# A change to a kernel

A Trainium2 kernel in raw Bass. Each change is traced through the code before it is run; then its result is given, and at the end why.

## The inputs

From the reference program:

~~~python
kernel_name = 'mk_gps_d1_gnn_r8_0aa927'
~~~

The reference program's inputs, by name, type and shape:

~~~text
x: float32 [6250, 256]
src: int32 [200000]
dst: int32 [200000]
L0_gnn_W: float32 [256, 256]
L0_gnn_attn_fc: float32 [4, 128]
L0_gnn_ln_gamma: float32 [256]
L0_gnn_ln_beta: float32 [256]
L0_gnn_ffn_w: float32 [256, 256]
L0_gnn_ffn_b: float32 [256]
L0_mix_Wqkv: float32 [768, 256]
L0_mix_bqkv: float32 [768]
L0_mix_Wproj: float32 [256, 256]
L0_mix_bproj: float32 [256]
L0_mix_temperature: float32 [1, 8, 1, 1]
L0_ffn_gamma: float32 [256]
L0_ffn_beta: float32 [256]
L0_ffn_Wr: float32 [256, 8]
L0_ffn_br: float32 [8]
L0_ffn_W1: float32 [8, 256, 512]
L0_ffn_b1: float32 [8, 512]
L0_ffn_W2: float32 [8, 512, 256]
L0_ffn_b2: float32 [8, 256]
~~~

## The kernel

This version passes the check below. Parts that the changes do not touch are left out, as marked.

~~~python
import math
from contextlib import ExitStack
import numpy as np
import concourse.bass as bass
from concourse import mybir
F32 = mybir.dt.float32
I32 = mybir.dt.int32
BF16 = mybir.dt.bfloat16
ALU = mybir.AluOpType
ACT = mybir.ActivationFunctionType
AX = mybir.AxisListType
P = 128
N = 6250
C = 256
E = 200000
NT = -(-N // P)
NP = NT * P
LAST = N - (NT - 1) * P
GH, GD = 4, 64
TW = C + GH
MH, MD = 8, 32
V1 = MD + 1
XD = MD + MD // 2
PAIRS = MH // 2
KVW = 2 * XD + 2 * V1
MAIN = MD // 2 * MD
TAIL = MD // 2 + MD + 1
FCH = MAIN // P
HEAD2 = 64
XE, HID = 8, 512
GT = 7
NG = NT // GT
TOK = GT * P
SEQ = 11
KEYS = 1 << SEQ
LEVELS = SEQ + 7
ROWBITS = 13
KEYTOP = 0x08000000
PADKEY = KEYTOP | ((1 << ROWBITS) - 1) << ROWBITS
EP = 125
EF = E // EP
U = 4
GE = U * P
NGR = -(-E // GE)
STEPS = -(-(NGR + NT - 1) // 4) * 4
LAPS = STEPS // 4
AGT = STEPS - NGR + 1
PLAN = 512
BIG = float(2.0 ** 100)
ROOM = 30800
SWAP1, SWAP2 = 32, 38
LATE = 5
LN_EPS = 1e-5
SCALE = float(MD) ** 0.25
# ... lines 55 to 57 left out
class At:
    def __init__(self, lap, slot, per):
        self.lap, self.slot, self.per = lap, slot, per
    @property
    def n(self):
        return self.lap * self.per + self.slot
    def __add__(self, d):
        s = self.slot + d
        return At(self.lap + s // self.per, s % self.per, self.per)
    def fixed(self):
        return isinstance(self.lap, int)
    def inside(self, end):
        return not self.fixed() or self.n < end
    def after(self, n):
        return not self.fixed() or self.n >= n
class Order:
    def __init__(self, engine, sem, idle=None):
        self.engine, self.sem, self.idle, self.count = engine, sem, idle, 0
    def mark(self, instruction):
        instruction.then_inc(self.sem, 1)
        self.count = self.count + 1
    def settle(self, alone=True):
        self.engine.wait_ge(self.sem, self.count)
        if self.idle is not None and alone:
            self.engine.sem_inc(self.idle, 1)
    def then(self, instruction, alone=True):
        self.mark(instruction)
        self.settle(alone)
    def laps(self, lap, base, per):
        self.count = base + lap * per
def build(nc, t):
    ctx = ExitStack()
    with ctx:
        _build(nc, t, ctx)
def _build(nc, t, ctx):
    def sb(name, shape, dt=F32):
        return ctx.enter_context(nc.sbuf_tensor(name, shape, dt))
    def sem(name):
        return ctx.enter_context(nc.semaphore(name))
    def over(ap, pattern, offset=0):
        return bass.AP(ap.tensor, ap.offset + offset, [list(ap.ap[0])] + [list(x) for x in pattern])
    table = nc.dram_tensor("table", [NP, TW], F32).ap()
    q_dram = nc.dram_tensor("q_dram", [NP, MH * XD], F32).ap()
    kv_dram = nc.dram_tensor("kv_dram", [NP, PAIRS, KVW], F32).ap()
    mix_dram = nc.dram_tensor("mix_dram", [NP, C], F32).ap()
    sorted_dram = nc.dram_tensor("sorted_dram", [P * KEYS // GE, GE], I32).ap()
    ident = sb("ident", [P, P])
    agg = sb("agg", [P, AGT, TW])
    sd_tab = sb("sd_tab", [P, NT, 2 * GH])
    row_tab = sb("row_tab", [P, NT, 2 * GH])
# ... lines 108 to 111 left out
    OHT = sb("OHT", [P, 4, U, P], BF16)
# ... lines 113 to 128 left out
    def carve(*shape, at=None):
# ... lines 130 to 139 left out
        elif len(shape) == 4:
            v = v.rearrange("p (a b c d) -> p a b c d", a=shape[0], b=shape[1], c=shape[2])
        return v
    key = [carve(KEYS), carve(KEYS)]
    flip = carve(8)
# ... lines 145 to 159 left out
    kvs = carve(2, PAIRS, KVW)
    whs = carve(2, TW)
    small = carve(2, 48)
    half = carve(2 * MH)
# ... lines 164 to 171 left out
    G = carve(4, U, TW)
    Gw = carve(2, U, TW)
    OH = carve(4, U, P)
    eb = carve(2, 3, U * GH)
    feat = carve(2, 2, MAIN)
    feat_tail = carve(2, 2, HEAD2)
# ... lines 178 to 220 left out
    pbank = [ctx.enter_context(nc.psum_tensor(f"bank{i}", [P, 512], F32)) for i in range(8)]
# ... lines 222 to 259 left out
    oht_copied = sem("oht_copied")
    s_made = sem("s_made")
    z_done = sem("z_done")
    w_done = sem("w_done")
    gw_done = sem("gw_done")
    agg_made = sem("agg_made")
    agg_added = sem("agg_added")
    unit_loaded = [sem(f"unit_loaded{i}") for i in range(4)]
    feat_done = sem("feat_done")
# ... lines 269 to 287 left out
    s_w4 = sem("s_w4")
    s_wb = sem("s_wb")
    s_w4e = sem("s_w4e")
    g_loaded = sem("g_loaded")
    x4_loaded = sem("x4_loaded")
    var_ready = sem("var_ready")
    rstd_ready = sem("rstd_ready")
    tr_ready = sem("tr_ready")
    tr_made = sem("tr_made")
    tr_copied = sem("tr_copied")
    ff_made = sem("ff_made")
    ff_copied = sem("ff_copied")
    logt_made = sem("logt_made")
    log_copied = sem("log_copied")
    log_made = sem("log_made")
    rexp_ask = sem("rexp_ask")
    rexp_done = sem("rexp_done")
    eps_ask = sem("eps_ask")
    eps_done = sem("eps_done")
    h_made = sem("h_made")
    h_copied = sem("h_copied")
    ye_made = sem("ye_made")
    ye_done = sem("ye_done")
    out_ready = sem("out_ready")
    out_stored = sem("out_stored")
    out_last = sem("out_last")
    x4_ask = sem("x4_ask")
    kv_parts = sem("kv_parts")
    wfull_ready = sem("wfull_ready")
    wt_made = sem("wt_made")
    wt_copied = sem("wt_copied")
    b2_made = sem("b2_made")
    b2_done = sem("b2_done")
    KL = -(-NT // 4)
    LAPS_K = PAIRS * KL
    assert NT % 4 == 1 and LAPS_K + NT < LAPS - 1
    def alone(engine, s, value):
        engine.wait_ge(s, value)
        engine.sem_inc(idle, 1)
    block = ctx.enter_context(nc.Block())
    @block.sync
    def _(sp):
        sp.wait_ge(s_vconst, 1)
        sp.dma_start(key[0][0:EP, 0:EF].bitcast(I32), t["src"].rearrange("(p f) -> p f", p=EP)).then_inc(s_edges_in, 16)
        sp.dma_start(key[1][0:EP, 0:EF].bitcast(I32), t["dst"].rearrange("(p f) -> p f", p=EP)).then_inc(s_edges_in, 16)
        def store_tile(a):
            rows = bass.ds(a.n * P, P)
            sp.wait_ge(proj_copied, a.n + 1)
            sp.dma_start(table[rows, :], whs[:, a.slot, :]).then_inc(st_out[a.slot], 16)
            sp.wait_ge(qkn_done, a.n + 1)
            sp.dma_start(q_dram[rows, :], qs[:, a.slot, :]).then_inc(st_out[a.slot], 16)
            sp.dma_start(kv_dram[rows, :, :], kvs[:, a.slot, :, :]).then_inc(st_out[a.slot], 16)
        def stores(first, end):
            with sp.Fori(first // 2, end // 2) as i:
                store_tile(At(i, 0, 2))
                store_tile(At(i, 1, 2))
        swaps = [0]
        def swap(bit):
            swaps[0] += 1
            sp.wait_ge(s_swap_ask, swaps[0])
            w = 32 << (bit - 5)
            for p0 in range(0, P, 2 * w):
                sp.dma_start(key[1][p0:p0 + w, :], key[0][p0 + w:p0 + 2 * w, :]).then_inc(s_swap, 16)
                sp.dma_start(key[1][p0 + w:p0 + 2 * w, :], key[0][p0:p0 + w, :]).then_inc(s_swap, 16)
        store_tile(At(0, 0, 2))
        store_tile(At(0, 1, 2))
        stores(2, SWAP1)
        swap(5)
        stores(SWAP1, SWAP2)
        swap(6)
        swap(5)
        stores(SWAP2, NT - 1)
        store_tile(At(NT // 2, 0, 2))
        sp.wait_ge(s_sorted, 1)
        sp.dma_start(sorted_dram.rearrange("(p g) e -> p (g e)", p=P), key[0][:, :].bitcast(I32)).then_inc(s_sorted_out, 16)
        sp.wait_ge(s_sorted_out, 16)
        sp.dma_start(firsts[0:1, :].bitcast(I32), sorted_dram[0:NGR, 0:1].rearrange("g e -> e g"), allow_slow_non_contiguous=True).then_inc(s_firsts, 16)
        for i in range(2):
            sp.wait_ge(st_out[i], 48 * ((NT + 1 - i) // 2))
        sp.wait_ge(s_plan, 1)
        sp.dma_start(w_proj[:, :, :], t["WprojT"].rearrange("(c p) n -> p c n", p=P)).then_inc(s_w3, 16)
        def load_k(pair, j, s):
            if isinstance(j, int) and j == 0:
                if pair:
                    sp.wait_ge(kv_parts, NT * pair)
            else:
                sp.wait_ge(kv_parts, NT * pair + 4 * j + s - 3)
            sp.dma_start(unit_in[:, s, :], kv_dram[bass.ds((4 * j + s) * P, P), pair, :]).then_inc(unit_loaded[s], 16)
        def load_q(q, s):
            if isinstance(q, int) and q == 0:
                sp.wait_ge(kv_parts, NT * PAIRS)
            else:
                sp.wait_ge(feat_done, 3 * (NT * PAIRS + 4 * q + s - 3))
            sp.dma_start(unit_in[:, s, 0:2 * XD], q_dram[bass.ds(q * P, P), s * 2 * XD:(s + 1) * 2 * XD]).then_inc(unit_loaded[s], 16)
        def store_mix(q):
            sp.wait_ge(mix_copied, q + 1)
            sp.dma_start(mix_dram[bass.ds(q * P, P), :], mixo[:, :]).then_inc(mix_stored, 16)
# ... lines 385 to 413 left out
        def loads(a):
            g = a.n
            rows = bass.ds(g * TOK, TOK)
            if a.after(1):
                sp.wait_ge(b2_done, GT * g)
            sp.dma_start(gb[:, :, :], table[rows, 0:C].rearrange("(a p) n -> p a n", p=P)).then_inc(g_loaded, 16)
# ... lines 420 to 433 left out
        def store_out(a):
            sp.wait_ge(out_ready, a.n + 1)
            sp.dma_start(t["out"][bass.ds(a.n * TOK, TOK), :].rearrange("(a p) n -> p a n", p=P), ga[a.slot][:, :, :]).then_inc(out_stored, 16)
# ... lines 437 to 447 left out
    def _(pool):
# ... lines 449 to 490 left out
        for h in range(GH):
            for part, col in ((1, h), (0, GH + h)):
                pool.dma_start(a_blk[GD * (h % 2):GD * (h % 2) + GD, h // 2, col:col + 1],
                               t["attn_fc"][h, part * GD:(part + 1) * GD].rearrange("(n a) -> n a", a=1), allow_slow_non_contiguous=True).then_inc(s_w, 16)
                n += 1
        pool.wait_ge(s_w, 16 * n)
        o.then(pool.tensor_scalar(fac[:, 0:MH], fac[:, 0:MH], SCALE * SCALE, None, ALU.mult))
        o.then(pool.memset(fac[:, MH:2 * MH], SCALE))
        def normalise_x(a):
            s = a.slot
            v = small[:, s, :]
            alone(pool, stats_done, a.n + 1)
            o.then(pool.tensor_scalar(v[:, 2:3], v[:, 1:2], 1.0 / C, LN_EPS, ALU.mult, ALU.add), alone=False)
            o.then(pool.tensor_tensor(v[:, 3:4], v[:, 2:3], half[:, 0:1], ALU.pow))
            if a.after(2):
                alone(pool, xt_made, a.n - 1)
            pool.tensor_scalar(xn[:, s, :], xb[:, s, :], v[:, 0:1], v[:, 3:4], ALU.add, ALU.mult).then_inc(xn_done, 1)
        def normalise_qk(a):
            s = a.slot
# ... lines 510 to 513 left out
            while w > 1:
                o.then(pool.tensor_tensor(q3[:, :, 0:w], q3[:, :, 0:w], q3[:, :, w:2 * w], ALU.add), alone=False)
                w //= 2
            r = v[:, 16:32]
            o.then(pool.tensor_tensor(r, q3[:, :, 0], q3[:, :, 1], ALU.add))
            o.mark(pool.tensor_scalar(r[:, 0:MH], r[:, 0:MH], SCALE * SCALE, 1e-24, ALU.mult, ALU.max))
            o.mark(pool.tensor_scalar(r[:, MH:2 * MH], r[:, MH:2 * MH], 1e-24, None, ALU.max))
            o.settle()
            o.then(pool.tensor_tensor(v[:, 32:48], r, half[:, :], ALU.pow), alone=False)
            o.then(pool.tensor_tensor(r, v[:, 32:48], fac[:, :], ALU.mult), alone=False)
            if a.after(2):
                pool.wait_ge(st_out[s], 48 * (a.lap))
            rb = r.unsqueeze(2).to_broadcast([P, 2 * MH, MD])
            q2 = qs[:, s, :].rearrange("p (h d) -> p h d", d=XD)
            k2 = over(kvs[:, s, 0, :], [[KVW, PAIRS], [XD, 2], [1, MD]])
# ... lines 529 to 539 left out
        def tile1(a):
            if a.inside(NT - 2):
                normalise_x(a + 2)
            normalise_qk(a)
        PER = 15
# ... lines 545 to 566 left out
        def take_index(k):
            if k.after(4):
                alone(pool, gathered[k.slot], 16 * U * k.lap)
            pool.tensor_copy(ixbuf[:, k.slot, :].bitcast(I32), col_step[:, bass.ds(k.n, 1), :].rearrange("p a u -> p (a u)")).then_inc(idx_ready, 1)
        def gather(k):
            if (k + 1).inside(STEPS):
                take_index(k + 1)
            if k.after(4):
                pool.wait_ge(gw_done, k.n - 3)
            alone(pool, idx_ready, k.n + 1)
            for u in range(U):
                pool.indirect_dma_start(G[:, k.slot, u, :], None, table,
                                        bass.IndirectOffsetOnAxis(ap=ixbuf[:, k.slot, u:u + 1].bitcast(I32), axis=0)
                                        ).then_inc(gathered[k.slot], 16)
# ... lines 581 to 596 left out
    def _(act):
# ... lines 598 to 600 left out
        def load_x(a):
            if a.after(2):
                act.wait_ge(xn_done, a.n - 1)
            if a.fixed() and a.n == NT - 1:
                act.dma_start(xb[0:LAST, a.slot, :], t["x"][(NT - 1) * P:N, :]).then_inc(x_loaded[a.slot], 16)
            else:
                act.dma_start(xb[:, a.slot, :], t["x"][bass.ds(a.n * P, P), :]).then_inc(x_loaded[a.slot], 16)
        def stats(a):
            s = a.slot
            act.wait_ge(x_loaded[s], 16 * (a.lap + 1))
            if a.after(2):
                act.wait_ge(xn_done, a.n - 1)
            o.then(act.activation(junk[:, 0, :], xb[:, s, :], ACT.Copy, scale=-1.0 / C, accum_out=small[:, s, 0:1]))
            act.activation(junk[:, 1, :], xb[:, s, :], ACT.Square, bias=small[:, s, 0:1],
                           accum_out=small[:, s, 1:2]).then_inc(stats_done, 1)
            act.wait_ge(stats_done, a.n + 1)
        def copy_xt(a):
            s = a.slot
            act.wait_ge(xt_made, a.n + 1)
            if a.after(2):
                act.wait_ge(proj_made, a.n - 1)
            act.activation(xnT[:, s, :, :].rearrange("p c n -> p (c n)"), pbank[0 + s][:, 0:2 * P], ACT.Copy).then_inc(xt_copied, 1)
        def copy_proj(a):
            s = a.slot
            act.wait_ge(proj_made, a.n + 1)
            if a.after(2):
                act.wait_ge(qkn_done, a.n - 1)
                act.wait_ge(st_out[s], 48 * a.lap)
            o.mark(act.activation(qk[:, s, :], pbank[2 + s][:, :], ACT.Copy))
            o.mark(act.activation(sq[:, s, :], pbank[2 + s][:, :], ACT.Square))
            o.mark(act.activation(kvs[:, s, :, 2 * XD:KVW], pbank[4 + s][:, 0:MH * V1].rearrange("p (a e) -> p a e", a=PAIRS), ACT.Copy))
            o.mark(act.activation(whs[:, s, :], pbank[6 + s][:, 0:TW], ACT.Copy))
            o.mark(act.activation(sd_tab[:, bass.ds(a.n, 1), :].rearrange("p a n -> p (a n)"), pbank[6 + s][:, C:WIDTH1], ACT.Copy))
            o.settle()
            act.sem_inc(proj_copied, 1)
        def tile1(a):
            if a.inside(NT - 3):
                load_x(a + 3)
            if a.inside(NT - 2):
                stats(a + 2)
            if a.inside(NT - 1):
                copy_xt(a + 1)
            copy_proj(a)
        PER = 6
        act.wait_ge(s_const, 2)
        load_x(At(0, 0, 2))
        load_x(At(0, 1, 2))
        stats(At(0, 0, 2))
        stats(At(0, 1, 2))
        load_x(At(1, 0, 2))
        copy_xt(At(0, 0, 2))
        tile1(At(0, 0, 2))
        tile1(At(0, 1, 2))
        base = o.count
        with act.Fori(1, NT // 2 - 2) as i:
            o.laps(i - 1, base, 2 * PER)
            tile1(At(i, 0, 2))
            tile1(At(i, 1, 2))
        o.count = base + 2 * PER * (NT // 2 - 3)
        for n in range(NT - 5, NT):
            tile1(At(n // 2, n % 2, 2))
        act.wait_ge(s_plan, 1)
        act.wait_ge(s_rowtab, 1)
        def copy_oht(k):
            s = k.slot
            if k.after(4):
                act.wait_ge(s_made, k.n - 3)
            i = act.value_load(istep[0:1, bass.ds(k.n, 1)], min_val=0, max_val=AGT - 1)
            o.mark(act.activation(rowt[:, s, :], row_pl[:, bass.ds(i, 1), :, :].rearrange("p a b n -> p (a b n)"), ACT.Copy))
            act.wait_ge(oht_made, k.n + 1)
            o.mark(act.activation(OHT[:, s, :, :].rearrange("p u n -> p (u n)"), pbank[0][:, :], ACT.Copy))
            o.settle()
            act.sem_inc(oht_copied, 1)
        def exps(k):
            act.wait_ge(z_done, k.n + 1)
            if k.after(2):
                act.wait_ge(agg_made, k.n - 1)
            act.activation(Gw[:, k.slot % 2, :, C:TW], eb[:, k.slot % 2, 2, :].rearrange("p (u h) -> p u h", u=U), ACT.Exp).then_inc(w_done, 1)
        def lap(i, mode="", q=None):
            for s in range(4):
                k = At(i, s, 4)
                if (k + 2).inside(STEPS):
                    copy_oht(k + 2)
                if mode == "q" and s == 0 and not (isinstance(q, int) and q == 0):
                    copy_yst(q - 1)
                if (k + 1).inside(STEPS):
                    exps(k + 1)
                if mode == "q":
                    q_part(q, s)
        def copy_yt():
            act.activation(yT[:, :, :].rearrange("p c n -> p (c n)"), pbank[6][:, 0:2 * P], ACT.Copy).then_inc(yt_copied, 1)
        def copy_yst(q):
            act.wait_ge(y_made, 4 * q + 4)
            for p0 in (0, 64):
                o.mark(act.activation(ysT[p0:p0 + V1, :], pbank[7][p0:p0 + V1, :], ACT.Copy))
            o.settle()
            act.sem_inc(yst_copied, 1)
        def copy_mix(q):
            act.wait_ge(mix_made, q + 1)
            if not isinstance(q, int) or q > 0:
                act.wait_ge(mix_stored, 16 * q)
            act.activation(mixo[:, :], pbank[6][:, 0:C], ACT.Copy).then_inc(mix_copied, 1)
        def q_part(q, s):
            first = isinstance(q, int) and q == 0
            for j in range(3):
                n = 12 * q + 3 * s + j
                act.wait_ge(ft_made, n + 1)
                if j == 0 and (not first or s >= 2):
                    act.wait_ge(y_made, 4 * q + s - 1)
                lo, w = 4 * j, min(4, 2 * FCH + 1 - 4 * j)
                act.activation(featT[:, s % 2, lo:lo + w, :].rearrange("p c n -> p (c n)"),
                               pbank[3 + j][:, 0:w * P], ACT.Copy).then_inc(ft_copied, 1)
            if not first and s == 2:
                act.wait_ge(yt_made, q)
                copy_yt()
            if not first and s == 3:
                copy_mix(q - 1)
        copy_oht(At(0, 0, 4))
        copy_oht(At(0, 1, 4))
        exps(At(0, 0, 4))
        PER = 8
        for pair in range(PAIRS):
            l0 = pair * KL
            lap(l0)
            base = o.count
            with act.Fori(l0 + 1, l0 + KL - 1) as i:
                o.laps(i - (l0 + 1), base, PER)
                lap(i)
            o.count = base + PER * (KL - 2)
            lap(l0 + KL - 1)
            act.wait_ge(kv_parts, NT * (pair + 1))
            if pair:
                act.wait_ge(kvc_made, 2 * pair)
            o.mark(act.activation(kvT[:, 0:512], pbank[5][:, :], ACT.Copy))
            for p0 in (MAIN, MAIN + HEAD2):
                o.mark(act.activation(kvT[:, p0:p0 + HEAD2], pbank[6][:, 0:HEAD2], ACT.Copy))
            o.settle()
            act.sem_inc(kvt_copied, 1)
        lap(LAPS_K, "q", 0)
        base = o.count
        with act.Fori(LAPS_K + 1, LAPS_K + NT) as i:
            o.laps(i - (LAPS_K + 1), base, PER + 2)
            lap(i, "q", i - LAPS_K)
        o.count = base + (PER + 2) * (NT - 1)
        copy_yst(NT - 1)
        act.wait_ge(yt_made, NT)
        copy_yt()
        copy_mix(NT - 1)
        base = o.count
        with act.Fori(LAPS_K + NT, LAPS - 1) as i:
            o.laps(i - (LAPS_K + NT), base, PER)
            lap(i)
        o.count = base + PER * (LAPS - 1 - LAPS_K - NT)
        lap(LAPS - 1)
        act.wait_ge(w_done, STEPS)
        act.sem_inc(s_act3_end, 1)
        act.wait_ge(s_w4, 16 * S4_LOADS)
        def copy_transposed(a, ph):
            for j in range(4):
                act.wait_ge(tr_made, (2 * a.n + ph) * 4 + j + 1)
                for c in range(2):
                    w = min(2, GT - 2 * j)
                    o.mark(act.activation(xT[a.slot][:, c, 2 * j * P:(2 * j + w) * P], pbank[j % 2][:, c * 2 * P:(c * 2 + w) * P], ACT.Copy))
                o.settle()
                act.sem_inc(tr_copied, 1)
        def prepare(a, part):
            if part == 0:
                act.wait_ge(eps_ask, a.n + 1)
                act.activation(den[:, :, :], den[:, :, :], ACT.Exp).then_inc(eps_done, 1)
            if part == 2:
                copy_transposed(a, 0)
            if part == 5:
                copy_transposed(a, 1)
        def copy_logits(a):
            act.wait_ge(logt_made, a.n + 1)
            flat = wT[0:XE, :, :].rearrange("p a n -> p (a n)")
            for hf in range(2):
                o.mark(act.activation(flat[:, hf * (TOK // 2):(hf + 1) * (TOK // 2)], pbank[hf][0:XE, 0:TOK // 2], ACT.Identity, bias=br[0:XE, 0:1]))
            o.settle()
            act.sem_inc(log_copied, 1)
        def exp_router(a):
            act.wait_ge(rexp_ask, a.n + 1)
            act.activation(rt[:, 7, :, 0], rt[:, 7, :, 0], ACT.Exp).then_inc(rexp_done, 1)
        def experts(a, ahead=True):
            for e in range(XE):
                if ahead:
                    prepare(a + 1, e)
                for c in range(4):
                    for hf in range(2):
                        n = (a.n * XE + e) * 8 + 2 * c + hf
                        act.wait_ge(h_made, n + 1)
                        if c == 0 and hf == 0 and (e or a.after(1)):
                            act.wait_ge(ye_made, (a.n * XE + e) * GT)
                        act.activation(hT[:, c, hf * (TOK // 2):(hf + 1) * (TOK // 2)], pbank[4 + (2 * c + hf) % 2][:, 0:TOK // 2],
# ... lines 795 to 813 left out
    def _(dve):
# ... lines 815 to 822 left out
        for j in range(7):
            o.then(dve.tensor_scalar(flipi[:, 0:1], flip[:, 0:1].bitcast(I32), j, 1, ALU.logical_shift_right, ALU.bitwise_and))
            o.then(dve.tensor_copy(pc[:, 10:11], flipi[:, 0:1]))
            o.then(dve.tensor_scalar(pc[:, 1 + j:2 + j], pc[:, 10:11], -2.0, 1.0, ALU.mult, ALU.add))
        o.mark(dve.memset(pc[:, 8:9], 1.0))
        o.settle()
# ... lines 829 to 852 left out
        def swap32():
            nonlocal cur
            o.then(dve.transpose(key[1 - cur][:, :], key[cur][:, :]))
            cur = 1 - cur
# ... lines 857 to 894 left out
        o.then(dve.tensor_copy(firsts[0:1, :], junk2[0:1, :].bitcast(I32)))
        o.then(dve.tensor_tensor(firsts[0:1, :], firsts[0:1, :], start_b[0:1, :], ALU.add))
        o.then(dve.memset(firsts[0:1, 0:1], 0.0))
        dve.sem_inc(s_firsts_b, 1)
        dve.wait_ge(s_firsts_b, 2)
        o.then(dve.tensor_copy(start_b[:, :], pbank[0][:, 0:NGR]))
        for b in range(4):
            o.then(dve.tensor_scalar(junk2[:, :], start_b[:, :], dsp[:, b:b + 1], None, ALU.is_le, ALU.add, accum_out=pc[:, b:b + 1]))
        o.then(dve.tensor_scalar(pc[:, 0:4], pc[:, 0:4], -1.0, None, ALU.add))
        o.mark(dve.tensor_copy(pidx[:, :], pc[:, 0:4]))
        o.then(dve.tensor_tensor(pc[:, 4:8], dsp[:, 0:4], pc[:, 0:4], ALU.subtract))
# ... lines 906 to 937 left out
        o.mark(dve.tensor_copy(row_tab[:, :, 0:GH], sd_tab[:, :, GH:2 * GH]))
        o.then(dve.tensor_tensor(sh, sd_tab[:, :, GH:2 * GH], dmax[:].unsqueeze(1).to_broadcast([P, NT, GH]), ALU.add))
        o.then(dve.scalar_tensor_tensor(sh, sh, 0.2, sh, ALU.mult, ALU.max))
        o.then(dve.memset(row_pl[:, :, :, :], 0.0))
# ... lines 942 to 952 left out
        o.mark(dve.memset(zero_b[:], 0.0))
        neg3 = neg_big[:, :].rearrange("p (u n) -> p u n", u=U)
        o.mark(dve.memset(neg3[:, :, 0:GH], -BIG))
        o.mark(dve.memset(neg3[:, :, GH:2 * GH], 0.0))
        dve.wait_ge(qkn_done, NT)
        for i in range(2):
            dve.wait_ge(st_out[i], 48 * ((NT + 1 - i) // 2))
        o.then(dve.memset(coef[:, 0:1], 1.0 / N))
        o.mark(dve.memset(coef[0:MD, 0:1], 0.5 / N))
        h = MD // 2
        for p0 in (0, HEAD2):
            o.mark(dve.memset(coef[p0 + MD:p0 + HEAD2, 1:2], SCALE ** 4 / N))
            o.mark(dve.memset(coef[p0:p0 + MD, 1:2], SCALE ** 2 / N))
            o.settle()
            o.mark(dve.memset(coef[p0 + MD:p0 + MD + h, 1:2], SCALE ** 2 / N))
            o.mark(dve.memset(coef[p0:p0 + h, 1:2], 1.0 / N))
        o.then(dve.memset(feat_tail[:, :, :, :], 0.0))
        o.mark(dve.memset(feat_tail[:, :, :, TAIL - 1:TAIL], 1.0))
        o.mark(dve.memset(kv_tail[:, :, :], 0.0))
        o.mark(dve.memset(ysT[:, :], 0.0))
        o.mark(dve.memset(zmax[:], -3e38))
        o.mark(dve.memset(agg[:], 0.0))
        o.settle()
        dve.sem_inc(s_plan, 1)
        dve.sem_inc(s_rowtab, 1)
        def one_hot(k):
            s = k.slot
            if k.after(4):
                dve.wait_ge(agg_made, k.n - 3)
            dve.tensor_tensor(OH[:, s, :, :], iota_f[:].unsqueeze(1).to_broadcast([P, U, P]),
                              row_step[:, bass.ds(k.n, 1), :].rearrange("p a u -> p (a u)").unsqueeze(2).to_broadcast([P, U, P]),
                              ALU.is_equal).then_inc(oh_done, 1)
        def scores(k):
            s, h = k.slot, k.slot % 2
            ps = pbank[1 + h][:, 512 - 8 * U:512].rearrange("p (u n) -> p u n", u=U)
            z, lk, e = (eb[:, h, j, :].rearrange("p (u n) -> p u n", u=U) for j in range(3))
            dve.wait_ge(s_made, k.n + 1)
            dve.wait_ge(gathered[s], 16 * U * (k.lap + 1))
            if k.after(2):
                dve.wait_ge(w_done, k.n - 1)
            o.then(dve.tensor_tensor(z, ps[:, :, 0:GH], G[:, s, :, C:TW], ALU.add))
            o.then(dve.scalar_tensor_tensor(lk, z, 0.2, z, ALU.mult, ALU.max))
            o.mark(dve.tensor_tensor(zmax[:], zmax[:], lk, ALU.max))
            dve.tensor_tensor(e, lk, ps[:, :, GH:2 * GH], ALU.subtract).then_inc(z_done, 1)
        def weigh(k):
            s, h = k.slot, k.slot % 2
            dve.wait_ge(w_done, k.n + 1)
            over_h = Gw[:, h, :, C:TW].unsqueeze(3).to_broadcast([P, U, GH, GD])
            dve.tensor_tensor(Gw[:, h, :, 0:C].rearrange("p u (h d) -> p u h d", h=GH),
                              G[:, s, :, 0:C].rearrange("p u (h d) -> p u h d", h=GH), over_h, ALU.mult).then_inc(gw_done, 1)
        def row_tile(k):
            return dve.value_load(istep[0:1, bass.ds(k.n, 1)], min_val=0, max_val=AGT - 1)
        def add(k, i):
            dve.wait_ge(agg_made, k.n + 1)
            if k.after(1):
                alone(dve, agg_added, k.n)
            row = agg[:, bass.ds(i, 1), :].rearrange("p a n -> p (a n)")
            dve.tensor_tensor(row, row, pbank[1 + k.slot % 2][:, 0:TW], ALU.add).then_inc(agg_added, 1)
        def features(unit, s, loads, used):
            dve.wait_ge(unit_loaded[s], 16 * loads)
            used()
            f, ft = feat[:, s % 2, :, :], feat_tail[:, s % 2, :, :]
            x = unit_in[:, s, :]
            h = MD // 2
            dve.tensor_tensor(f.rearrange("p h (d i) -> p h d i", i=MD), over(x, [[XD, 2], [0, h], [1, MD]]),
                              over(x, [[XD, 2], [1, h], [1, MD]]), ALU.mult).then_inc(feat_done, 1)
            dve.tensor_tensor(ft[:, :, 0:h], over(x, [[XD, 2], [1, h]]), over(x, [[XD, 2], [1, h]], h), ALU.mult).then_inc(feat_done, 1)
            dve.tensor_copy(ft[:, :, h:h + MD], over(x, [[XD, 2], [1, MD]])).then_inc(feat_done, 1)
        def k_features(pair, j, s):
            def used():
                if isinstance(j, int) and j == 0 and s < 2:
                    if pair:
                        dve.wait_ge(kv_parts, NT * pair)
                else:
                    dve.wait_ge(kv_parts, NT * pair + 4 * j + s - 1)
            per_pair = KL if s == 0 else KL - 1
            features(NT * pair + 4 * j + s, s, per_pair * pair + j + 1, used)
        def q_features(q, s):
            def used():
                if isinstance(q, int) and q == 0 and s < 2:
                    dve.wait_ge(kv_parts, NT * PAIRS)
                else:
                    dve.wait_ge(ft_made, 3 * (4 * q + s - 1))
            per_pair = KL if s == 0 else KL - 1
            features(NT * PAIRS + 4 * q + s, s, per_pair * PAIRS + q + 1, used)
        def normalise_y(q):
            dve.wait_ge(untr_made, q + 1)
            y3 = over(pbank[6][:, :], [[64, MH], [1, V1]])
            o.then(dve.reciprocal(yrec[:, :], y3[:, :, 0]))
            if not isinstance(q, int) or q > 0:
                dve.wait_ge(yt_made, q)
            o.then(dve.tensor_tensor(ysb[:, :].rearrange("p (h d) -> p h d", h=MH), y3[:, :, 1:V1],
                                     yrec[:, :].unsqueeze(2).to_broadcast([P, MH, MD]), ALU.mult))
            dve.sem_inc(y_done, 1)
        def lap(i, extra=None):
            for s in range(4):
                k = At(i, s, 4)
                weigh(k)
                if k.after(1):
                    tile = row_tile(k + -1)
                if extra is not None:
                    extra(s)
                if (k + 1).inside(STEPS):
                    scores(k + 1)
                if k.after(1):
                    add(k + -1, tile)
                if (k + 3).inside(STEPS):
                    one_hot(k + 3)
        def q_extra(q):
            def extra(s):
                q_features(q, s)
                if s == 1 and not (isinstance(q, int) and q == 0):
                    normalise_y(q - 1)
            return extra
        one_hot(At(0, 0, 4))
        one_hot(At(0, 1, 4))
        one_hot(At(0, 2, 4))
        scores(At(0, 0, 4))
        STEP = 3
        for pair in range(PAIRS):
            l0 = pair * KL
            lap(l0, lambda s: k_features(pair, 0, s))
            base = o.count
            per = 4 * STEP
            with dve.Fori(1, KL - 1) as j:
                o.laps(j - 1, base, per)
                lap(j + l0, lambda s: k_features(pair, j, s))
            o.count = base + per * (KL - 2)
            lap(l0 + KL - 1, lambda s: k_features(pair, KL - 1, s) if s == 0 else None)
            for half_ in range(2):
                dve.wait_ge(kvc_made, 2 * pair + half_ + 1)
                if half_ == 0:
                    for c in range(FCH):
                        src = over(pbank[7][:, :], [[HEAD2, 2], [1, V1]], c * P)
                        o.mark(dve.tensor_scalar(kvm[:, 2 * pair:2 * pair + 2, c, :], src, coef[:, 0:1] if c == 0 else 1.0 / N, None, ALU.mult))
                else:
                    for p0 in (0, HEAD2):
                        o.mark(dve.tensor_scalar(kv_tail[p0:p0 + TAIL, pair, p0:p0 + V1], pbank[7][p0:p0 + TAIL, p0:p0 + V1], coef[p0:p0 + TAIL, 1:2], None, ALU.mult))
                o.settle()
                dve.sem_inc(kvc_copied, 1)
        lap(LAPS_K, q_extra(0))
        base = o.count
        per = 4 * STEP + 2
        with dve.Fori(1, NT) as q:
            o.laps(q - 1, base, per)
# ... lines 1098 to 1106 left out
        lap(LAPS - 1)
        add(At(LAPS - 1, 3, 4), row_tile(At(LAPS - 1, 3, 4)))
        dve.wait_ge(agg_added, STEPS)
        o.then(dve.tensor_reduce(dmax[:], zmax[:].rearrange("p u h -> p h u"), AX.X, ALU.max))
        dve.sem_inc(s_edges_end, 1)
        dve.wait_ge(s_w4, 16 * S4_LOADS)
        dve.wait_ge(s_mall, 2)
        def variance(src):
            for j in range(GT):
                o.mark(dve.bn_stats(st[:, j, :], src[:, j, :]))
            alone(dve, vord_s, o.count)
            for j in range(GT):
                o.mark(dve.bn_aggr(mv[:, j, :], st[:, j, :]))
            o.settle()
            o.then(dve.tensor_scalar(mv[:, :, 1], mv[:, :, 1], LN_EPS, None, ALU.add))
            dve.sem_inc(var_ready, 1)
        def norm(g, n, src, dst, gamma=None, beta=None):
            dve.wait_ge(rstd_ready, 3 * g + n + 1)
            for j in range(GT):
                o.mark(dve.tensor_scalar(dst[:, j, :], src[:, j, :], mv[:, j, 0:1], rs[:, j:j + 1], ALU.subtract, ALU.mult))
            o.settle()
            if gamma is not None:
                o.then(dve.tensor_tensor(dst, dst, gamma.unsqueeze(1).to_broadcast([P, GT, C]), ALU.mult))
                o.then(dve.tensor_tensor(dst, dst, beta.unsqueeze(1).to_broadcast([P, GT, C]), ALU.add))
        L, eq, r1, m1, r2, m2, tmp, w = (rt[:, j, :, :] for j in range(8))
        def top(values, mask, best):
            o.then(dve.tensor_reduce(best[:, :, 0], values, AX.X, ALU.max))
            o.then(dve.tensor_tensor(eq, values, best[:, :, 0:1].to_broadcast([P, GT, XE]), ALU.is_equal))
            o.then(dve.tensor_tensor(eq, eq, dsp[:, 32:40].unsqueeze(1).to_broadcast([P, GT, XE]), ALU.mult))
            o.then(dve.tensor_reduce(best[:, :, 1], eq, AX.X, ALU.max))
            o.then(dve.tensor_tensor(mask, eq, best[:, :, 1:2].to_broadcast([P, GT, XE]), ALU.is_equal))
        def prepare(a, part):
            g, x = a.n, ga[a.slot]
            tiles = bass.ds(g * GT, GT)
            if part == 0:
                o.then(dve.tensor_tensor(den[:, :, :], mxs[:].unsqueeze(1).to_broadcast([P, GT, GH]), row_tab[:, tiles, GH:2 * GH], ALU.subtract))
                dve.sem_inc(eps_ask, 1)
                dve.wait_ge(eps_done, g + 1)
                o.then(dve.tensor_scalar(den[:, :, :], den[:, :, :], 1e-15, None, ALU.mult))
                o.then(dve.tensor_tensor(den[:, :, :], den[:, :, :], agg[:, tiles, C:TW], ALU.add))
                o.then(dve.reciprocal(den[:, :, :], den[:, :, :]))
                if a.after(2):
                    dve.wait_ge(out_stored, 16 * (g - 1))
                for hh in range(GH):
                    o.mark(dve.tensor_tensor(x[:, :, hh * GD:(hh + 1) * GD], agg[:, tiles, hh * GD:(hh + 1) * GD],
                                             den[:, :, hh:hh + 1].to_broadcast([P, GT, GD]), ALU.mult))
                o.settle()
                dve.wait_ge(g_loaded, 32 * g + 16)
                o.then(dve.tensor_tensor(x, x, gb[:, :, :], ALU.add))
                dve.sem_inc(x4_ask, 1)
                variance(x)
# ... lines 1158 to 1160 left out
            if part == 3:
                for j in range(GT):
                    dve.wait_ge(ff_made, g * GT + j + 1)
                    if j == 0:
                        dve.sem_inc(x4_ask, 1)
                    dve.tensor_tensor(x[:, j, :], pbank[2 + j % 2][:, 0:C], ff_b[:, :], ALU.add).then_inc(ff_copied, 1)
                dve.wait_ge(ff_copied, (g + 1) * GT)
                dve.wait_ge(x4_loaded, 32 * (g + 1))
                o.then(dve.scalar_tensor_tensor(gb[:, :, :], x, 0.0, gb[:, :, :], ALU.max, ALU.add))
                if a.fixed() and g == 0:
                    dve.wait_ge(s_wb, 16)
                o.then(dve.tensor_tensor(gb[:, :, :], gb[:, :, :], b_proj.unsqueeze(1).to_broadcast([P, GT, C]), ALU.add))
                dve.wait_ge(g_loaded, 32 * g + 32)
                o.then(dve.tensor_tensor(gb[:, :, :], gb[:, :, :], gc[:, :, :], ALU.add))
                variance(gb)
            if part == 4:
# ... lines 1177 to 1180 left out
            if part == 6:
                dve.wait_ge(log_made, g + 1)
                o.then(dve.tensor_copy(L, pbank[2][:, 0:GT * XE].rearrange("p (a e) -> p a e", a=GT)))
                top(L, m1, r1)
                o.then(dve.scalar_tensor_tensor(tmp, m1, -3e38, L, ALU.mult, ALU.add))
                top(tmp, m2, r2)
                o.then(dve.tensor_tensor(w[:, :, 0], r2[:, :, 0], r1[:, :, 0], ALU.subtract))
                dve.sem_inc(rexp_ask, 1)
            if part == 7:
# ... lines 1190 to 1194 left out
                for j in range(GT):
                    dve.wait_ge(b2_made, g * GT + j + 1)
                    dve.tensor_tensor(x[:, j, :], gb[:, j, :], pbank[2 + j % 2][:, 0:C], ALU.add).then_inc(b2_done, 1)
        def router_weights(a):
            dve.wait_ge(rexp_done, a.n + 1)
            o.then(dve.tensor_scalar(r1[:, :, 2], w[:, :, 0], 1.0, None, ALU.add))
            o.then(dve.reciprocal(r1[:, :, 3], r1[:, :, 2]))
            o.then(dve.tensor_tensor(r1[:, :, 4], r1[:, :, 3], w[:, :, 0], ALU.mult))
            o.mark(dve.tensor_tensor(m1, m1, r1[:, :, 3:4].to_broadcast([P, GT, XE]), ALU.mult))
            o.mark(dve.tensor_tensor(m2, m2, r1[:, :, 4:5].to_broadcast([P, GT, XE]), ALU.mult))
            o.settle()
            o.then(dve.tensor_tensor(wfull[a.slot], m1, m2, ALU.add))
            dve.sem_inc(wfull_ready, 1)
        def experts(a, ahead=True):
            y = ga[a.slot]
            for e in range(XE):
                if ahead:
                    prepare(a + 1, e)
                for j in range(GT):
# ... lines 1214 to 1219 left out
                    dve.scalar_tensor_tensor(y[:, j, :], pbank[6 + (e * GT + j) % 2][:, 0:C], wfull[a.slot][:, j, e:e + 1], y[:, j, :],
                                             ALU.mult, ALU.add).then_inc(ye_done, 1)
                if ahead and e == 6:
                    router_weights(a + 1)
            dve.wait_ge(ye_done, (a.n + 1) * XE * GT)
            dve.sem_inc(out_ready, 1)
        o.then(dve.tensor_scalar(dsp[:, 32:40], dsp[:, 8:16], -1.0, float(XE), ALU.mult, ALU.add))
        base = o.count
        for part in range(XE):
# ... lines 1229 to 1241 left out
    def _(pe):
# ... lines 1243 to 1249 left out
        def transpose_x(a):
            s = a.slot
            pe.wait_ge(xn_done, a.n + 1)
            if a.after(2):
                pe.wait_ge(xt_copied, a.n - 1)
            for c in range(2):
                ins = pe.transpose(pbank[s][:, c * P:(c + 1) * P], xn[:, s, c * P:(c + 1) * P], ident[:])
            ins.then_inc(xt_made, 1)
        def project(a):
            s = a.slot
            pe.wait_ge(xt_copied, a.n + 1)
            if a.after(2):
                pe.wait_ge(proj_copied, a.n - 1)
            row = last_row if a.fixed() and a.n == NT - 1 else ones
# ... lines 1264 to 1270 left out
        def tile1(a):
            if a.inside(NT - 1):
                transpose_x(a + 1)
            project(a)
# ... lines 1275 to 1300 left out
        def open_kv():
            for bnk, w in ((5, MAIN), (6, HEAD2)):
                z = zero_b[:].unsqueeze(1).to_broadcast([P, 4, P]) if w == MAIN else zero_b[:, 0:w]
                pe.matmul(pbank[bnk][:, 0:w], zero_b[:], z, start=True, stop=False, skip_group_check=True)
        def transpose_oh(k):
            s = k.slot
            pe.wait_ge(oh_done, k.n + 1)
            if k.after(1):
                pe.wait_ge(oht_copied, k.n)
            for u in range(U):
                ins = pe.transpose(pbank[0][:, u * P:(u + 1) * P], OH[:, s, u, :], ident[:])
            ins.then_inc(oht_made, 1)
        def row_scores(k):
            s, h = k.slot, k.slot % 2
            pe.wait_ge(oht_copied, k.n + 1)
            if k.after(2):
                pe.wait_ge(z_done, k.n - 1)
            w = 2 * GH
            out = pbank[1 + h][:, 512 - U * w:512]
            pe.matmul(out, ones_b[:], neg_big[:], start=True, stop=False, skip_group_check=True)
            for u in range(U):
                for j in range(4):
                    ins = pe.matmul(out[:, u * w:(u + 1) * w], OHT[:, s, u, :], rowt[:, s, j * w:(j + 1) * w],
                                    start=False, stop=(j == 3), skip_group_check=True)
            ins.then_inc(s_made, 1)
        def sum_rows(k):
            s, h = k.slot, k.slot % 2
            pe.wait_ge(gw_done, k.n + 1)
            if k.after(2):
                pe.wait_ge(agg_added, k.n - 1)
            for u in range(U):
                ins = pe.matmul(pbank[1 + h][:, 0:TW], OH[:, s, u, :], Gw[:, h, u, :], start=(u == 0), stop=(u == U - 1))
            ins.then_inc(agg_made, 1)
        def kv_part(pair, j, s):
            pe.wait_ge(feat_done, 3 * (NT * pair + 4 * j + s + 1))
            for hh in range(2):
                v1 = unit_in[:, s, 2 * XD + hh * V1:2 * XD + (hh + 1) * V1]
                for bnk, f in ((5, feat[:, s % 2, hh, :]), (6, feat_tail[:, s % 2, hh, :])):
                    ins = pe.matmul(pbank[bnk][HEAD2 * hh:HEAD2 * hh + V1, 0:MAIN if bnk == 5 else HEAD2], v1, f,
                                    start=False, stop=False, skip_group_check=True)
            ins.then_inc(kv_parts, 1)
        def kv_turn(pair):
            pe.wait_ge(kvt_copied, pair + 1)
            if pair:
                pe.wait_ge(kvc_copied, 2 * pair)
            for c in range(4):
                ins = pe.transpose(pbank[7][:, c * P:(c + 1) * P], kvT[:, c * P:(c + 1) * P], ident[:])
            ins.then_inc(kvc_made, 1)
            pe.wait_ge(kvc_copied, 2 * pair + 1)
            pe.transpose(pbank[7][:, 0:P], kvT[:, MAIN:MAIN + 2 * HEAD2], ident[:]).then_inc(kvc_made, 1)
        def ft_part(q, s):
            first = isinstance(q, int) and q == 0
            pe.wait_ge(feat_done, 3 * (NT * PAIRS + 4 * q + s + 1))
            for j in range(3):
                n = 12 * q + 3 * s + j
                if not first or s > 0:
                    pe.wait_ge(ft_copied, n - 2)
                for x in range(4 if j < 2 else 1):
                    src = feat[:, s % 2, j, x * P:(x + 1) * P] if j < 2 else feat_tail[:, s % 2, :, :].rearrange("p h n -> p (h n)")
                    ins = pe.transpose(pbank[3 + j][:, x * P:(x + 1) * P], src, ident[:])
                ins.then_inc(ft_made, 1)
        def y_part(q, s):
            pe.wait_ge(ft_copied, 12 * q + 3 * s + 3)
            if s == 0 and not (isinstance(q, int) and q == 0):
                pe.wait_ge(yst_copied, q)
            out = pbank[7][:, s * P:(s + 1) * P]
            pe.matmul(out[0:HEAD2 + V1, :], kv_tail[:, s, :], featT[:, s % 2, 2 * FCH, :], start=True, stop=False, skip_group_check=True)
            for hh in range(2):
                for c in range(FCH):
                    ins = pe.matmul(out[HEAD2 * hh:HEAD2 * hh + V1, :], kvm[:, 2 * s + hh, c, :], featT[:, s % 2, hh * FCH + c, :],
                                    start=False, stop=(c == FCH - 1), skip_group_check=True)
            ins.then_inc(y_made, 1)
# ... lines 1373 to 1390 left out
        def lap(i, extra=None, middle=None):
            for s in range(4):
                k = At(i, s, 4)
                if (k + 2).inside(STEPS):
                    transpose_oh(k + 2)
                if middle is not None:
                    middle(s)
                sum_rows(k)
                if (k + 2).inside(STEPS):
                    row_scores(k + 2)
                if extra is not None:
                    extra(s)
        def q_extra(q):
            def extra(s):
                if s != 1 and not (isinstance(q, int) and q == 0):
                    tail_part(q - 1, max(s - 1, 0))
                y_part(q, s)
            return extra
        transpose_oh(At(0, 0, 4))
        transpose_oh(At(0, 1, 4))
# ... lines 1411 to 1430 left out
        lap(LAPS - 1)
        pe.wait_ge(agg_made, STEPS)
        pe.sem_inc(s_pe3_end, 1)
        pe.wait_ge(s_w4, 16 * S4_LOADS)
        pe.wait_ge(mix_copied, NT)
        pe.wait_ge(agg_added, STEPS)
        def transposes(a, ph):
            g = a.n
            pe.wait_ge(tr_ready, 2 * g + ph + 1)
            for j in range(4):
# ... lines 1441 to 1443 left out
                elif ph > 0:
                    pe.wait_ge(tr_copied, (2 * g + ph) * 4)
                elif a.after(1):
                    pe.wait_ge(wt_copied, g)
                for jj in range(min(2, GT - 2 * j)):
# ... lines 1449 to 1452 left out
        def prepare(a, part):
# ... lines 1454 to 1456 left out
            if part == 3:
                pe.wait_ge(tr_copied, (2 * g + 1) * 4)
                for j in range(GT):
                    if j >= 2:
                        pe.wait_ge(ff_copied, g * GT + j - 1)
                    elif a.after(1):
                        pe.wait_ge(b2_done, g * GT)
                    for c in range(2):
# ... lines 1465 to 1479 left out
        def router(a):
            pe.wait_ge(tr_copied, (2 * a.n + 2) * 4)
            for hf in range(2):
                for c in range(2):
                    ins = pe.matmul(pbank[hf][0:XE, 0:TOK // 2], wr[:, c, :], xT[a.slot][:, c, hf * (TOK // 2):(hf + 1) * (TOK // 2)],
                                    start=(c == 0), stop=(c == 1))
            ins.then_inc(logt_made, 1)
        def second_bias(a):
            pe.wait_ge(wt_copied, a.n + 1)
            pe.wait_ge(ff_copied, (a.n + 1) * GT)
            for j in range(GT):
                if j >= 2:
                    pe.wait_ge(b2_done, a.n * GT + j - 1)
                pe.matmul(pbank[2 + j % 2][:, 0:C], wT[0:XE, j, :], b2[0:XE, :], start=True, stop=True).then_inc(b2_made, 1)
        def experts(a, ahead=True):
            x = xT[a.slot]
            for e in range(XE):
                if ahead:
                    prepare(a + 1, e)
                for c in range(4):
                    for hf in range(2):
                        r = 2 * c + hf
                        n = (a.n * XE + e) * 8 + r
                        if a.after(1) or e or r >= 2:
                            pe.wait_ge(h_copied, n - 1)
                        for kc in range(2):
# ... lines 1506 to 1512 left out
                for j in range(GT):
                    n = (a.n * XE + e) * GT + j
                    pe.wait_ge(h_copied, (a.n * XE + e + 1) * 8 - (1 if (j + 1) * P <= TOK // 2 else 0))
                    if e or j >= 2 or a.after(1):
                        pe.wait_ge(ye_done, n - 1)
                    for c in range(4):
# ... lines 1519 to 1533 left out
INPUTS = ("x", "src", "dst", "W", "WT", "attn_fc", "ln_gamma", "ln_beta", "ffn_w", "ffn_b", "WqkvT", "bqkv",
          "WprojT", "bproj", "temp", "gamma", "beta", "Wr", "br", "W1", "b1p", "W2", "b2")
def kernel(**inputs):
# ... lines 1537 to 1548 left out
    for name in INPUTS:
        a = _np.ascontiguousarray(laid[name])
        arrays["in_" + name] = a
        t[name] = nc.dram_tensor("in_" + name, a.shape, mybir.dt.from_np(a.dtype), kind="ExternalInput").ap()
    t["out"] = nc.dram_tensor("out", (N, C), F32, kind="ExternalOutput").ap()
# ... lines 1554 to 1557 left out
~~~

## The check

Each version is built for the chip and then run in the instruction-level simulator with its race detector on. The run must end, and the outputs must be finite and agree with the reference within bounds. A version can fail by a data race, a semaphore race, a deadlock, NaN or inf, wrong values, a read of memory that it has not written, or a refusal by the build. The simulator fills memory that was never written with NaN and refuses most reads of bytes that still belong to an earlier tile. The race detector takes semaphore waits and drains, with what follows from them, as order. Queue order serves between TensorE's matmuls and transposes, except in the row-tile case below; on another engine it does not order a compute instruction's write after an earlier compute instruction's read, whatever the distance. It also counts as data races, when nothing orders them, two engines on one PSUM bank and 32-partition quadrant, reads included; two matmuls from different row tiles of one tiling mode into one bank and quadrant; and two Pool instructions in which different Q7 cores both read or both write the same 16 partitions, the cores being counted from each operand's start partition. A wait on an engine's compute instruction covers its earlier compute instructions. Most reads of SBUF or PSUM bytes last written under another tensor's name are refused, padding included.

## Change 1, to the kernel above

~~~diff
--- before.py
+++ after.py
@@ -324,6 +324,8 @@
     def alone(engine, s, value):
         engine.wait_ge(s, value)
         engine.sem_inc(idle, 1)
+    def w_bank(k):
+        return pbank[1 + k.slot % 2][:, 320:320 + U * GH].rearrange("p (u h) -> p u h", u=U)
     block = ctx.enter_context(nc.Block())
     @block.sync
     def _(sp):
@@ -674,8 +676,10 @@
         def exps(k):
             act.wait_ge(z_done, k.n + 1)
             if k.after(2):
-                act.wait_ge(agg_made, k.n - 1)
-            act.activation(Gw[:, k.slot % 2, :, C:TW], eb[:, k.slot % 2, 2, :].rearrange("p (u h) -> p u h", u=U), ACT.Exp).then_inc(w_done, 1)
+                act.wait_ge(agg_added, k.n - 1)
+            e = eb[:, k.slot % 2, 2, :].rearrange("p (u h) -> p u h", u=U)
+            act.activation(w_bank(k), e, ACT.Exp).then_inc(w_done, 1)
+            act.activation(Gw[:, k.slot % 2, :, C:TW], e, ACT.Exp).then_inc(w_done, 1)
         def lap(i, mode="", q=None):
             for s in range(4):
                 k = At(i, s, 4)
@@ -752,7 +756,7 @@
             lap(i)
         o.count = base + PER * (LAPS - 1 - LAPS_K - NT)
         lap(LAPS - 1)
-        act.wait_ge(w_done, STEPS)
+        act.wait_ge(w_done, 2 * STEPS)
         act.sem_inc(s_act3_end, 1)
         act.wait_ge(s_w4, 16 * S4_LOADS)
         def copy_transposed(a, ph):
@@ -989,15 +993,15 @@
             dve.wait_ge(s_made, k.n + 1)
             dve.wait_ge(gathered[s], 16 * U * (k.lap + 1))
             if k.after(2):
-                dve.wait_ge(w_done, k.n - 1)
+                dve.wait_ge(w_done, 2 * (k.n - 1))
             o.then(dve.tensor_tensor(z, ps[:, :, 0:GH], G[:, s, :, C:TW], ALU.add))
             o.then(dve.scalar_tensor_tensor(lk, z, 0.2, z, ALU.mult, ALU.max))
             o.mark(dve.tensor_tensor(zmax[:], zmax[:], lk, ALU.max))
             dve.tensor_tensor(e, lk, ps[:, :, GH:2 * GH], ALU.subtract).then_inc(z_done, 1)
         def weigh(k):
             s, h = k.slot, k.slot % 2
-            dve.wait_ge(w_done, k.n + 1)
-            over_h = Gw[:, h, :, C:TW].unsqueeze(3).to_broadcast([P, U, GH, GD])
+            dve.wait_ge(w_done, 2 * (k.n + 1))
+            over_h = w_bank(k).unsqueeze(3).to_broadcast([P, U, GH, GD])
             dve.tensor_tensor(Gw[:, h, :, 0:C].rearrange("p u (h d) -> p u h d", h=GH),
                               G[:, s, :, 0:C].rearrange("p u (h d) -> p u h d", h=GH), over_h, ALU.mult).then_inc(gw_done, 1)
         def row_tile(k):
@@ -1052,10 +1056,10 @@
                     tile = row_tile(k + -1)
                 if extra is not None:
                     extra(s)
+                if k.after(1):
+                    add(k + -1, tile)
                 if (k + 1).inside(STEPS):
                     scores(k + 1)
-                if k.after(1):
-                    add(k + -1, tile)
                 if (k + 3).inside(STEPS):
                     one_hot(k + 3)
         def q_extra(q):
~~~

### Trace

1. The diff, hunk by hunk.
- Hunk 1: new `w_bank(k)`, columns 320:336 of `pbank[1 + k.slot % 2]`, shape [P, 4, 4], fp32.
- Hunk 2: `exps` waits on `agg_added` instead of `agg_made`, writes the exp twice (into `w_bank(k)`, then `Gw[..., C:TW]`), two `w_done` increments per step.
- Hunk 3: final ScalarE wait becomes `2 * STEPS`.
- Hunk 4: `scores` waits `2 * (k.n - 1)`; `weigh` waits `2 * (k.n + 1)` and reads `w_bank(k)`.
- Hunk 5: VectorE `lap` issues `add(k-1)` before `scores(k+1)`.

2. Numbers and legality. NGR = 391, NT = 49, STEPS = ceil(439/4)*4 = 440. In banks 1 and 2, `sum_rows` writes 0:260, `row_scores` writes 480:512, and `w_bank` takes 320:336, so the columns are disjoint. ScalarE writes fp32 to PSUM, a 4-byte write. `weigh` has one PSUM tensor input (`over_h`) and one SBUF input (`G`), within the one-PSUM-input limit. `exps(k)` writes `w_bank(k)` under the bank's own name before `weigh(k)` reads it, ordered by `w_done`. In the edge laps no matmul accumulates on 320:336, so the written-bits do not matter to it there.

3. Counts of `w_done`. After `exps(k)` the value is 2k+2. `weigh(k)` waits 2k+2: both activations of step k. `scores(k)` waits 2k-2: `exps(k-2)` done, which frees `eb[:, h]`. The final value is 880 = 2*STEPS. All increments come from ScalarE, so each wait has one way to be met. No other printed line waits on `w_done`.

4. Orders per step.
- VectorE: weigh(k), extra, add(k-1), scores(k+1), one_hot(k+3).
- TensorE: transpose_oh(k+2), middle, sum_rows(k), row_scores(k+2), extra.
- ScalarE: copy_oht(k+2), copy_yst(q-1) at s == 0 of the q laps from q = 1 on, exps(k+1), q_part.

The Trainium skill, page "PSUM — Partial Sum Buffer", states that two engines on one bank and quadrant collide even at disjoint columns and even when both read. Every user of bank 1+h must therefore be ordered against every other. The users with parity h are row_scores, scores, exps, weigh, sum_rows and add.

5. exps(k) against TensorE and earlier VectorE work. `exps(k)` waits `z_done >= k+1`, so scores(k) is done; scores(k) waited `s_made >= k+1`, so row_scores(k) is done, and with it the earlier sum_rows(k-2). `agg_added >= k-1` covers add(k-2), which followed weigh(k-2) on VectorE. Example k=2: `z_done >= 3`, `agg_added >= 1`, meaning add(0). The `agg_made` wait that went away guarded `Gw[:, h, :, C:TW]` against sum_rows(k-2); add(k-2) waits `agg_made >= k-1`, so that order survives through `agg_added`.

6. exps(k) against later users. weigh(k) waits `w_done >= 2k+2`. sum_rows(k) waits `gw_done >= k+1`, after weigh(k). row_scores(k+2) follows sum_rows(k) in the TensorE queue, behind that wait. add(k) waits `agg_made >= k+1`. The chain exps(k), weigh(k), sum_rows(k) is closed, which also orders weigh's bank read before both TensorE writes.

7. weigh(k) against earlier TensorE writes: through `w_done`, `z_done`, `s_made` it follows row_scores(k). Against the next ScalarE write, exps(k+2) waits `agg_added >= k+1`, add(k), later on VectorE than weigh(k). That covers the write-after-read on `w_bank`.

8. The reorder. Is add(k-1) ordered against row_scores(k+1)? Both use bank `1 + (k+1) % 2`. On TensorE, step k-1 issues sum_rows(k-1), which increments `agg_made` to k, and then row_scores(k+1). `add(k-1)` reads `pbank[1 + k.slot % 2][:, 0:TW]` after these waits:
- `dve.wait_ge(agg_made, k.n + 1)`, here value k: sum_rows(k-1) only.
- `alone(dve, agg_added, k.n)`: VectorE's own previous add.

In the old order scores(k+1) came first with `dve.wait_ge(s_made, k.n + 1)`, value k+2, so row_scores(k+1) had finished before add(k-1) read the bank. After the swap, VectorE has seen only `s_made >= k+1` from scores(k).

9. Other routes from row_scores(k+1) to add(k-1). weigh(k) waits `w_done >= 2k+2`, exps(k). Before exps(k), ScalarE ran copy_oht(k+1), whose waits are `s_made >= k-2` and `oht_made >= k+2`. transpose_oh(k+1) stands at the head of TensorE step k-1, before row_scores(k+1), so it does not cover it. `k_features(pair, j, s)` waits `kv_parts >= NT*pair + 4j + s - 1`, which is the part of step k-2; for pair 0, j=0, s<2 it waits on nothing from TensorE. one_hot(k+2) waited `agg_made >= k-1`. None reaches row_scores(k+1).

10. The reverse direction: does row_scores(k+1) wait for add(k-1)? Its printed waits are `oht_copied >= k+2` and `z_done >= k`, the latter being scores(k-1), issued before add(k-1). copy_oht(k+1) follows exps(k-1) on ScalarE, which waited `agg_added >= k-2`, add(k-3). transpose_oh(k+1) waited on one_hot(k+1), issued in VectorE step k-2. sum_rows(k-1) waited `agg_added >= k-2` and `gw_done >= k`. All of these precede add(k-1).

11. First trips. VectorE step 1: weigh(1), k_features(0,0,1), add(0) with `agg_made >= 1`, reading bank 1, columns 0:260, all partitions. TensorE step 0: sum_rows(0) sets `agg_made` to 1, then row_scores(2) (slot 2, h=0) writes bank 1, columns 480:512, 17 matmuls. Nothing in steps 8 to 10 orders these two. Middle trip: add(20) against row_scores(22), again bank 1, with `agg_made >= 21` as the latest TensorE knowledge. Last trips: add(438) and add(439) have no row_scores partner, since 440 is outside STEPS. The TensorE prologue and loop driver are left out; the pair lies wholly within the printed `lap` functions.

12. Timing of that pair. add(k-1) also follows weigh(k), which needs scores(k) and exps(k), so row_scores(k+1) may often finish earlier in time. The check counts only waits and drains, with what follows from them, as order between two engines, and the pair recurs unordered on about 438 steps, TensorE write against VectorE read in one bank and all four quadrants.

13. Deadlock? exps(k+1) needs add(k-1) and scores(k+1), both in VectorE step k; these need sum_rows(k-1), row_scores(k+1) and copy_oht(k+1), all from earlier steps; weigh(k+1) comes after. exps(0) and exps(1) skip the `agg_added` wait. The dependencies run backwards only, so no cycle forms.

14. Same-engine neighbours. The two activations share the input `e` and write different memories. `Order` counts are unchanged, since `add` uses no `o.mark`. `scores` still waits for its own inputs.

15. Weighing. The new PSUM staging is legal, counted correctly and ordered by `w_done`, `gw_done` and `agg_added`. The swap in hunk 5 removes the only wait, `s_made`, that placed add(k-1) after row_scores(k+1) on the shared bank. The bytes are disjoint, so values would stay right; the expected first failure is a PSUM bank conflict at add(0) against row_scores(2) on bank 1.

Verdict before the run: it fails with a data race (chance of passing: 10 in 100).

### Result

The version failed with a data race.

~~~text
PsumBankConflict: PSUM bank conflict (core 0): DVE READ(bank1) and the earlier PE WRITE(bank1) both use PSUM bank 1, partitions 0-31, and nothing orders them: the earlier instruction is PE instruction #600 and engine DVE is only synchronized with PE instructions through #583.
Prior Instruction I-11857 :  PE Matmult out=[dt.float32@bank1_set+504:[[512, 128], [1, 8]]] in=[dt.bfloat16@rowt_set+88:[[128, 128], [1, 8]], dt.bfloat16@OHT_set+1408:[[2048, 128], [1, 128]]] start_tensor_calc=False stop_tensor_calc=True tile_size=(128, 128) tile_position=(0, 0)  update:S[s_made]++1
Current Instruction I-6044 : DVE TensorTensor out=[dt.float32@agg_set:R[DVE_tmp_6049][[13000, 128], [1, 260]]] in=[dt.float32@agg_set:R[DVE_tmp_6049][[13000, 128], [1, 260]], dt.float32@bank1_set:[[512, 128], [1, 260]]] op=AluOpType.add  update:S[agg_added]++1
~~~

## Trying a fix

Step 8's missing order: PE #600 is the last of row_scores(2)'s 17 matmuls, DVE's add(0) knows only sum_rows(0), #583. Hunk 5 set it off. A repair can supply `s_made >= k.n + 2` before `add(k + -1, tile)`; a wait there keeps the new order.

~~~diff
--- before.py
+++ after.py
@@ -1058,4 +1058,6 @@
                     extra(s)
                 if k.after(1):
+                    if (k + 1).inside(STEPS):
+                        dve.wait_ge(s_made, k.n + 2)
                     add(k + -1, tile)
                 if (k + 1).inside(STEPS):
~~~

The wait makes every add(k-1) follow row_scores(k+1), the value that scores(k+1) awaits just afterwards. For k = 439 no such matmul exists, and the guard skips the wait. No deadlock should arise: row_scores(k+1) needs copy_oht(k+1) and scores(k-1), both earlier. exps(k+1) still follows add(k-1) and scores(k+1). The remaining risk is a second bank conflict around the new ScalarE writes or in the left-out loop drivers; the traced chains make that unlikely. Chance of passing: 88 in 100.

The patched version passed the check.

The run confirms that `s_made` ahead of `add` closes the fault; it was not run on a chip. The patch cures it and keeps the swap, giving up any overlap of `add(k - 1)` with `row_scores(k + 1)`. By the printed waits, putting `add` back behind `scores(k + 1)` would serve too, though that was not run. The try's "add(0)", "row_scores(2)" and "sum_rows(0)" are likely: the message prints no step, and its offsets fit slot 2.

## Why change 1 failed

The rule comes from the check's statement and from the Trainium skill, page "PSUM — Partial Sum Buffer": two engines that use one bank and quadrant at the same time collide, reads included, even at disjoint columns; the check asks for a wait that orders them. Before the change, `scores(k + 1)` ran first, and its `dve.wait_ge(s_made, k.n + 1)` protected the `add` behind it. On a chip, overlap in time would raise the collision error and likely corrupt the read.

The trace in hindsight. Step 8 decided it, and step 11 named the bank, the columns and the 17 matmuls. Step 15 is false for a chip in "The bytes are disjoint, so values would stay right": by the skill's PSUM page colliding readers mostly get wrong data, and disjoint columns still collide, as step 4 itself said. Timing, raised in step 12, does not excuse the pair.

Step 12's "about 438 steps" is likely too high, and step 15's "the only wait" likely does not hold on every step. Step 9 did not list `normalise_y(q - 1)`, which in the q laps from q = 1 on runs at s == 1 before `add(k - 1)` and waits `untr_made`. Its TensorE side is left out, but is likely `tail_part(q - 1, 0)`, called after `row_scores(k + 1)` in TensorE's step k-1. The first trips have no such wait.

The patched version keeps `w_bank`, its counts and the new order of `add` and `scores`, which bears out steps 2, 3, 5 to 7 and 13 for the simulator.

To carry over. When two calls on one engine swap places, list the waits of the call that moved later and check what they ordered for the other call, including another engine's reads and writes in other columns of the same PSUM bank and quadrant.
